# Event times in the second L1 product (the 512-to-256 Strassen–Winograd stage), pair 1: eviction, add and statistics of the first output block

A Trainium2 kernel in Tile, reviewed for correctness before it was run.

## The reference

~~~python
import numpy as np
import jax
import jax.numpy as jnp
def _softmax(x, axis=-1):
    return jax.nn.softmax(x, axis=axis)
def _gelu(x):
    return jax.nn.gelu(x, approximate=True)
def _silu(x):
    return jax.nn.silu(x)
def _sigmoid(x):
    return jax.nn.sigmoid(x)
def _layernorm(x, axis=-1, eps=1e-5):
    m = jnp.mean(x, axis=axis, keepdims=True)
    v = jnp.var(x, axis=axis, keepdims=True)
    return (x - m) / jnp.sqrt(v + eps)
def _scatter_add(tgt, idx, src, axis=0):
    return tgt.at[idx].add(src)
def _segment_sum(src, seg, n):
    return jax.ops.segment_sum(src, seg, n)
kernel_name = 'mk_adj_preln_d4_adj_256_f066d0'
def setup_inputs(seed: int = 0):
    np.random.seed(seed)
    _w = jnp.asarray
    def _rec_inputs():
        import jax
        import jax.numpy as jnp
        _gk = jax.random.key(seed)
        x = -0.000125 + 0.9999 * jax.random.normal(jax.random.fold_in(_gk, 1), (128, 64, 256), jnp.float32)
        _a = jax.random.bernoulli(jax.random.fold_in(_gk, 2), 0.125, (64, 64))
        _a = jnp.logical_or(_a, jnp.swapaxes(_a, -1, -2))
        _a = jnp.logical_or(_a, jnp.eye(64, dtype=bool))
        _af = _a.astype(jnp.float32)
        _af = _af * jax.random.uniform(jax.random.fold_in(_gk, 3), (64, 64), jnp.float32, 0.05, 0.000488281)
        adj = _af
        return x, adj
    x, adj = _rec_inputs()
    def _L0_gnn_setup():
        import jax, jax.numpy as jnp
        import numpy as np
        B, T, D, H = (64, 2048, 256, 256)
        MAX_SKIP = 4
        def _lstm_last(Wih, Whh, bih, bhh, xs):
            N, _, Hd = xs.shape
            bias = bih + bhh
            def step(carry, x_t):
                h, c = carry
                g = x_t @ Wih.T + h @ Whh.T + bias
                i, f, gg, o = jnp.split(g, 4, axis=-1)
                c = jax.nn.sigmoid(f) * c + jax.nn.sigmoid(i) * jnp.tanh(gg)
                h = jax.nn.sigmoid(o) * jnp.tanh(c)
                return ((h, c), None)
            init = (jnp.zeros((N, Hd), xs.dtype), jnp.zeros((N, Hd), xs.dtype))
            (h_last, _), _ = jax.lax.scan(step, init, jnp.swapaxes(xs, 0, 1))
            return h_last
        key = jax.random.key(seed)
        ks = jax.random.split(key, 8)
        s = 0.05
        x = jax.random.normal(ks[0], (B, T, D), jnp.float32)
        adj = jax.random.uniform(ks[1], (T, T), jnp.float32) / T
        Wg0 = jax.random.normal(ks[2], (D, H), jnp.float32) * s
        bg0 = jnp.zeros((H,), jnp.float32)
        Wg1 = jax.random.normal(ks[3], (H, H), jnp.float32) * s
        bg1 = jnp.zeros((H,), jnp.float32)
        Wih = jax.random.normal(ks[4], (MAX_SKIP, 4 * H, H), jnp.float32) * s
        Whh = jax.random.normal(ks[5], (MAX_SKIP, 4 * H, H), jnp.float32) * s
        bih = jax.random.normal(ks[6], (MAX_SKIP, 4 * H), jnp.float32) * s
        bhh = jax.random.normal(ks[7], (MAX_SKIP, 4 * H), jnp.float32) * s
        return dict(x=x, adj=adj, Wg0=Wg0, bg0=bg0, Wg1=Wg1, bg1=bg1, Wih=Wih, Whh=Whh, bih=bih, bhh=bhh)
    _L0_gnn_all = _L0_gnn_setup()
    _L0_gnn_in = {k: v for k, v in _L0_gnn_all.items() if k in ('Wg0', 'bg0', 'Wg1', 'bg1', 'Wih', 'Whh', 'bih', 'bhh', )}
    del _L0_gnn_all
    def _L1_gnn_setup():
        import jax, jax.numpy as jnp
        import numpy as np
        EPS = 1e-05
        def _batchnorm(x, gamma, beta):
            mu = jnp.mean(x, axis=0)
            var = jnp.var(x, axis=0)
            return (x - mu) * jax.lax.rsqrt(var + EPS) * gamma + beta
        key = jax.random.key(seed)
        ks = jax.random.split(key, 4)
        b, n, d, h, o = (32, 2048, 256, 512, 256)
        features = jax.random.normal(ks[0], (b, n, d), dtype=jnp.float32)
        A = jax.random.uniform(ks[1], (n, n), dtype=jnp.float32)
        lim1 = float(np.sqrt(6.0 / (d + h)))
        W1 = jax.random.uniform(ks[2], (h, d), minval=-lim1, maxval=lim1, dtype=jnp.float32)
        b1 = jnp.zeros((h,), jnp.float32)
        lim2 = float(np.sqrt(6.0 / (h + o)))
        W2 = jax.random.uniform(ks[3], (o, h), minval=-lim2, maxval=lim2, dtype=jnp.float32)
        b2 = jnp.zeros((o,), jnp.float32)
        g1 = jnp.ones((h,), jnp.float32)
        be1 = jnp.zeros((h,), jnp.float32)
        g2 = jnp.ones((o,), jnp.float32)
        be2 = jnp.zeros((o,), jnp.float32)
        return {'features': features, 'A': A, 'W1': W1, 'b1': b1, 'g1': g1, 'be1': be1, 'W2': W2, 'b2': b2, 'g2': g2, 'be2': be2}
    _L1_gnn_all = _L1_gnn_setup()
    _L1_gnn_in = {k: v for k, v in _L1_gnn_all.items() if k in ('W1', 'b1', 'g1', 'be1', 'W2', 'b2', 'g2', 'be2', )}
    del _L1_gnn_all
    def _L2_gnn_setup():
        import jax, jax.numpy as jnp
        import numpy as np
        B, J, F_IN, F_OUT = (16384, 17, 256, 256)
        key = jax.random.key(seed)
        k1, k2, k3, k4 = jax.random.split(key, 4)
        gain = 1.414
        bound = gain * np.sqrt(6.0 / (F_IN + F_OUT))
        W = jax.random.uniform(k2, (3, F_IN, F_OUT), dtype=jnp.float32, minval=-bound, maxval=bound)
        stdv = 1.0 / np.sqrt(F_OUT)
        bias = jax.random.uniform(k4, (F_OUT,), dtype=jnp.float32, minval=-stdv, maxval=stdv)
        return {'x': jax.random.normal(k1, (B, J, F_IN), dtype=jnp.float32), 'W': W, 'adj': jax.random.uniform(k3, (J, J), dtype=jnp.float32), 'bias': bias}
    _L2_gnn_all = _L2_gnn_setup()
    _L2_gnn_in = {k: v for k, v in _L2_gnn_all.items() if k in ('W', 'bias', )}
    del _L2_gnn_all
    def _L3_gnn_setup():
        import jax, jax.numpy as jnp
        import numpy as np
        NEG = -1e+30
        key = jax.random.key(seed)
        ks = jax.random.split(key, 4)
        B, T, C = (4, 4096, 256)
        x = jax.random.normal(ks[0], (B, T, C), dtype=jnp.float32)
        adj_mask = jax.random.normal(ks[1], (T, T), dtype=jnp.float32)
        Wqkv = jax.random.normal(ks[2], (C, 3 * C), dtype=jnp.float32) * (1.0 / np.sqrt(C))
        Wo = jax.random.normal(ks[3], (C, C), dtype=jnp.float32) * (1.0 / np.sqrt(C))
        return {'x': x, 'adj_mask': adj_mask, 'Wqkv': Wqkv, 'Wo': Wo}
    _L3_gnn_all = _L3_gnn_setup()
    _L3_gnn_in = {k: v for k, v in _L3_gnn_all.items() if k in ('Wqkv', 'Wo', )}
    del _L3_gnn_all
    return {
        "x": x,
        "adj": adj,
        "L0_gnn_Wg0": _L0_gnn_in["Wg0"],
        "L0_gnn_bg0": _L0_gnn_in["bg0"],
        "L0_gnn_Wg1": _L0_gnn_in["Wg1"],
        "L0_gnn_bg1": _L0_gnn_in["bg1"],
        "L0_gnn_Wih": _L0_gnn_in["Wih"],
        "L0_gnn_Whh": _L0_gnn_in["Whh"],
        "L0_gnn_bih": _L0_gnn_in["bih"],
        "L0_gnn_bhh": _L0_gnn_in["bhh"],
        "L1_gnn_W1": _L1_gnn_in["W1"],
        "L1_gnn_b1": _L1_gnn_in["b1"],
        "L1_gnn_g1": _L1_gnn_in["g1"],
        "L1_gnn_be1": _L1_gnn_in["be1"],
        "L1_gnn_W2": _L1_gnn_in["W2"],
        "L1_gnn_b2": _L1_gnn_in["b2"],
        "L1_gnn_g2": _L1_gnn_in["g2"],
        "L1_gnn_be2": _L1_gnn_in["be2"],
        "L2_gnn_W": _L2_gnn_in["W"],
        "L2_gnn_bias": _L2_gnn_in["bias"],
        "L3_gnn_Wqkv": _L3_gnn_in["Wqkv"],
        "L3_gnn_Wo": _L3_gnn_in["Wo"],
    }
def reference(x, adj, L0_gnn_Wg0, L0_gnn_bg0, L0_gnn_Wg1, L0_gnn_bg1, L0_gnn_Wih, L0_gnn_Whh, L0_gnn_bih, L0_gnn_bhh, L1_gnn_W1, L1_gnn_b1, L1_gnn_g1, L1_gnn_be1, L1_gnn_W2, L1_gnn_b2, L1_gnn_g2, L1_gnn_be2, L2_gnn_W, L2_gnn_bias, L3_gnn_Wqkv, L3_gnn_Wo):
    import jax
    import jax.numpy as jnp
    def _L0_gnn_ref(x, adj, Wg0, bg0, Wg1, bg1, Wih, Whh, bih, bhh):
        import jax, jax.numpy as jnp
        import numpy as np
        B, T, D, H = (64, 2048, 256, 256)
        MAX_SKIP = 4
        def _lstm_last(Wih, Whh, bih, bhh, xs):
            N, _, Hd = xs.shape
            bias = bih + bhh
            def step(carry, x_t):
                h, c = carry
                g = x_t @ Wih.T + h @ Whh.T + bias
                i, f, gg, o = jnp.split(g, 4, axis=-1)
                c = jax.nn.sigmoid(f) * c + jax.nn.sigmoid(i) * jnp.tanh(gg)
                h = jax.nn.sigmoid(o) * jnp.tanh(c)
                return ((h, c), None)
            init = (jnp.zeros((N, Hd), xs.dtype), jnp.zeros((N, Hd), xs.dtype))
            (h_last, _), _ = jax.lax.scan(step, init, jnp.swapaxes(xs, 0, 1))
            return h_last
        h = jax.nn.relu(jnp.einsum('ts,bsh->bth', adj, x @ Wg0 + bg0))
        h = jax.nn.relu(jnp.einsum('ts,bsh->bth', adj, h @ Wg1 + bg1))
        Bv, Tv, Hd = h.shape
        for p in range(1, MAX_SKIP + 1):
            nw = Tv // p
            wins = h[:, :nw * p, :].reshape(Bv * nw, p, Hd)
            last = _lstm_last(Wih[p - 1], Whh[p - 1], bih[p - 1], bhh[p - 1], wins)
            idx = jnp.arange(nw) * p + (p - 1)
            h = h.at[:, idx, :].set(last.reshape(Bv, nw, Hd))
        return h
    def _L1_gnn_ref(features, A, W1, b1, g1, be1, W2, b2, g2, be2):
        import jax, jax.numpy as jnp
        import numpy as np
        EPS = 1e-05
        def _batchnorm(x, gamma, beta):
            mu = jnp.mean(x, axis=0)
            var = jnp.var(x, axis=0)
            return (x - mu) * jax.lax.rsqrt(var + EPS) * gamma + beta
        b, n, d = features.shape
        A_norm = A + jnp.eye(n, dtype=A.dtype)
        deg = jnp.sum(A_norm, axis=0) + jnp.sum(A_norm, axis=1) - jnp.diagonal(A_norm)
        dinv = jax.lax.rsqrt(deg)
        A_hat = A_norm * dinv[:, None] * dinv[None, :]
        agg = jnp.einsum('nm,bmd->bnd', A_hat, features)
        x = agg.reshape(-1, d)
        h = jax.nn.relu(_batchnorm(x @ W1.T + b1, g1, be1))
        out = h @ W2.T + b2
        out = _batchnorm(out, g2, be2)
        return out.reshape(b, n, -1)
    def _L2_gnn_ref(x, W, adj, bias):
        import jax, jax.numpy as jnp
        import numpy as np
        B, J, F_IN, F_OUT = (16384, 17, 256, 256)
        adj_0 = jnp.diag(jnp.diagonal(adj))
        adj_1 = jnp.triu(adj, k=1)
        adj_2 = jnp.tril(adj, k=-1)
        h = jnp.einsum('bjf,kfo->kbjo', x, W)
        out = jnp.einsum('ij,bjo->bio', adj_0, h[0]) + jnp.einsum('ij,bjo->bio', adj_1, h[1]) + jnp.einsum('ij,bjo->bio', adj_2, h[2])
        return out + bias[None, None, :]
    def _L3_gnn_ref(x, adj_mask, Wqkv, Wo):
        import jax, jax.numpy as jnp
        import numpy as np
        NEG = -1e+30
        B, T, C = x.shape
        qkv = x @ Wqkv
        q, k, v = jnp.split(qkv, 3, axis=-1)
        scale = 1.0 / jnp.sqrt(jnp.asarray(C, dtype=x.dtype))
        scores = jnp.einsum('btd,bsd->bts', q, k) * scale + adj_mask
        causal = jnp.tril(jnp.ones((T, T), dtype=bool))
        scores = jnp.where(causal, scores, NEG)
        attn = jax.nn.softmax(scores, axis=-1)
        y = jnp.einsum('bts,bsd->btd', attn, v)
        return y @ Wo
    h = jnp.maximum(_layernorm(x, axis=-1), 0.0)
    x = x + _L0_gnn_ref(h, adj, L0_gnn_Wg0, L0_gnn_bg0, L0_gnn_Wg1, L0_gnn_bg1, L0_gnn_Wih, L0_gnn_Whh, L0_gnn_bih, L0_gnn_bhh)
    h = jnp.maximum(_layernorm(x, axis=-1), 0.0)
    x = x + _L1_gnn_ref(h, adj, L1_gnn_W1, L1_gnn_b1, L1_gnn_g1, L1_gnn_be1, L1_gnn_W2, L1_gnn_b2, L1_gnn_g2, L1_gnn_be2)
    h = jnp.maximum(_layernorm(x, axis=-1), 0.0)
    x = x + _L2_gnn_ref(h, L2_gnn_W, adj, L2_gnn_bias)
    h = jnp.maximum(_layernorm(x, axis=-1), 0.0)
    x = x + _L3_gnn_ref(h, adj, L3_gnn_Wqkv, L3_gnn_Wo)
    return x
~~~

## The kernel before

This version gave wrong values:

~~~text
output 0 (128, 64, 256): relative error 3.089e-01 (under 2e-2 is asked for); farthest at (24, 0, 130): -7.0923333168029785 for 0.559992790222168
~~~

Parts that the change does not touch are left out, as marked.

~~~python
from contextlib import ExitStack
import concourse.bass as bass
import concourse.tile as tile
from concourse import mybir
from concourse.bass import ts
from concourse.masks import make_identity
from concourse._compat import with_exitstack
F32 = mybir.dt.float32
AF = mybir.ActivationFunctionType
ALU = mybir.AluOpType
AX = mybir.AxisListType
P = 128
EPS = 1e-5
NEG = -1e30
@with_exitstack
def kernel_body(ctx: ExitStack, tc: tile.TileContext, a: dict, out: bass.AP):
    nc = tc.nc
    x = a["x"]
    B, T, D = x.shape
    NT = B * T
    KC = D // P
    SUP = 512
    NS = NT // SUP
    Q = SUP // P
    GRP = 2048
    NG = NT // GRP
    GB = GRP // T
    SG = GRP // SUP
    H1 = a["W1T"].shape[1]
    HC = H1 // P
    NL = a["WihT"].shape[0]
    G4 = a["WihT"].shape[2]
    NM = G4 // P
# ... lines 34 to 38 left out
    const = ctx.enter_context(tc.tile_pool(name="const", bufs=1))
    lns = ctx.enter_context(tc.tile_pool(name="lns", bufs=3))
    dram = ctx.enter_context(tc.tile_pool(name="dram", bufs=1, space=bass.MemoryType.DRAM))
    hpool = ctx.enter_context(tc.tile_pool(name="hpool", bufs=1))
    sums_of = ctx.enter_context(tc.tile_pool(name="sums_of", bufs=1, reuse_waits="tile"))
    lstm = ExitStack()
    lwb = lstm.enter_context(tc.tile_pool(name="lwb", bufs=1))
    def other_end(name, bufs):
        scope = ExitStack()
        return scope, scope.enter_context(tc.tile_pool(name=name, bufs=bufs, side="right"))
# ... lines 49 to 52 left out
    def new_banks(**n):
# ... lines 54 to 56 left out
        for name, bufs in n.items():
            scope = ExitStack()
            banks[name] = scope, scope.enter_context(tc.tile_pool(
                name=name, bufs=bufs, space=bass.MemoryType.PSUM, reuse_waits="tile"))
    def bank(pool="psum"):
        return banks[pool][1].tile([P, 512], F32, tag="ps", name="ps")
    new_banks(psum=8)
    def load_const(name, src, shape, pool=const, queue=nc.sync):
        t = pool.tile(shape, F32, tag=name, name=name)
# ... lines 66 to 73 left out
    ident = const.tile([P, P], F32, tag="ident", name="ident")
    make_identity(nc, ident)
    ones = first.tile([P, P], F32, tag="ones", name="ones")
    nc.gpsimd.memset(ones, 1.0)
    mhalf = const.tile([P, 8], F32, tag="mhalf", name="mhalf")
    nc.gpsimd.memset(mhalf, -0.5)
    eps = const.tile([P, 1], F32, tag="eps", name="eps")
    nc.gpsimd.memset(eps, EPS)
    def block_diag(name, src):
        t = first.tile([P, P], F32, tag=name, name=name)
# ... lines 84 to 90 left out
    warm = const.tile([P, 1], F32, tag="warm", name="warm")
    nc.scalar.activation(warm, mhalf[:, 0:1], AF.Relu)
    con = {}
    def more_constants():
        con["wg1p"] = weight("wg1p", a["Wg1"], first)
        con["wg1"] = first.tile([P, 7, P], F32, tag="wg1", name="wg1")
# ... lines 97 to 104 left out
        con["w1"] = hlast.tile([P, 7, 2, P], F32, tag="w1", name="w1")
# ... lines 106 to 109 left out
    lbias = const.tile([P, NL, NM], F32, tag="lbias", name="lbias")
    rs_col = const.tile([P, 1], F32, tag="rs_col", name="rs_col")
    rsb = first.tile([P, D], F32, tag="rsb", name="rsb")
    rs_row = first.tile([P, P], F32, tag="rs_row", name="rs_row")
    ahT = const.tile([P, P], F32, tag="ahT", name="ahT")
    deg = const.tile([P, 4], F32, tag="deg", name="deg")
    parts = first.tile([P, 4, P], F32, tag="parts", name="parts")
    parts_d = dram.tile([P, 4, P], F32, tag="parts_d", name="parts_d")
# ... lines 118 to 123 left out
    def adjacencies():
        nc.vector.tensor_add(lbias, con["bih"], con["bhh"])
        yield
        scr = first.tile([P, P], F32, tag="scr", name="scr")
# ... lines 128 to 139 left out
    def degrees():
        dd = first.tile([P, P], F32, tag="dd", name="dd")
# ... lines 142 to 159 left out
    def norm_of(pool, src):
        st = pool.tile([P, Q, 6], F32, tag="ln_st", name="ln_st")
        mv = pool.tile([P, Q, 2], F32, tag="ln_mv", name="ln_mv")
        rn = pool.tile([P, 2, Q], F32, tag="ln_rn", name="ln_rn")
# ... lines 164 to 175 left out
    def layernorm_relu(pool, src, tag="ln_h", bufs=None):
        rn = norm_of(pool, src)
        h = pool.tile([P, Q, D], F32, tag=tag, name=tag, bufs=bufs)
        normalize_relu(h, src, rn)
        return h
    def aggregate(pool, h, mT, tag, bufs=None):
        g = pool.tile([P, KC, SUP], F32, tag=tag, name=tag, bufs=bufs)
# ... lines 183 to 187 left out
        return g
    def to_token_major(src, add, dst):
        for q2 in range(0, Q, 2):
            p_ = bank().rearrange("p (q d) -> p q d", q=2)
            for q in range(2):
                for c in range(KC):
                    nc.tensor.transpose(p_[:, q, ts(c, P)], src(c, q2 + q), ident)
            nc.vector.tensor_add(dst[:, q2 : q2 + 2, :], add[:, q2 : q2 + 2, :], p_)
    hT = [(hpool if g < NG - 1 else hlast).tile([P, KC, GRP], F32, tag=f"hT{g}", name=f"hT{g}")
          for g in range(NG)]
# ... lines 198 to 214 left out
    OF = (None, A11, A12, S4, A22, S1, S2, S3)
    def load_lstm(src, tag, pool):
        w = pool.tile([P, 7, 4, P], F32, tag=tag, name=tag)
# ... lines 218 to 228 left out
    GATES = (("i", 0, AF.Sigmoid), ("g", 2, AF.Tanh), ("f", 1, AF.Sigmoid), ("o", 3, AF.Sigmoid))
    ROUND, HALF = 10.0, SUP // 2
    with tc.tile_pool(name="pa", bufs=2) as pa, tc.tile_pool(name="pax", bufs=3) as pax:
        events, wih0, made = [], [], []
        def graph_part(s):
# ... lines 234 to 236 left out
            def load():
                v["xt"] = pax.tile([P, Q, D], F32, tag="xt", name="xt")
                for part in ([slice(q, q + 1) for q in range(Q)] if s < 2 else [slice(0, Q)]):
                    nc.sync.dma_start(v["xt"][:, part, :], x_r[s, :, part, :])
            def new_norm():
                v["st"] = pa.tile([P, Q, 6], F32, tag="ln_st", name="ln_st", bufs=3)
                v["mv"] = pa.tile([P, Q, 2], F32, tag="ln_mv", name="ln_mv", bufs=3)
                v["rn"] = pa.tile([P, 2, Q], F32, tag="ln_rn", name="ln_rn", bufs=3)
                v["h"] = pa.tile([P, Q, D], F32, tag="ln_h", name="ln_h")
            def stats(q):
                nc.vector.bn_stats(v["st"][:, q, :], v["xt"][:, q, :])
                nc.vector.bn_aggr(v["mv"][:, q, :], v["st"][:, q, :])
# ... lines 249 to 258 left out
            def aggregate0(g, h, c):
                if c == 0:
                    v[g] = pa.tile([P, KC, SUP], F32, tag=g, name=g)
# ... lines 262 to 273 left out
            def weighed(k):
                if k == 0:
                    v["h1"] = pa.tile([P, Q, D], F32, tag="h1", name="h1")
# ... lines 277 to 283 left out
            def sums(k):
                if k == 0:
                    v["t"] = pa.tile([P, 4, HALF], F32, tag="t", name="t")
# ... lines 287 to 296 left out
            def begun(o, n, name):
                if name == "c":
                    v["h2"] = pa.tile([P, KC, SUP], F32, tag="h2", name="h2")
                nc.vector.scalar_tensor_tensor(
                    v["h2"][:, o, ts(n, HALF)].rearrange("p (q n) -> p q n", q=2),
                    rs_row[:, None, :].to_broadcast([P, 2, P]), con["bg1"][:, o : o + 1],
                    v["q", name].rearrange("p (q n) -> p q n", q=2), op0=ALU.mult, op1=ALU.add)
            def add(o, n, name):
                h2 = v["h2"][:, o, ts(n, HALF)]
                nc.vector.tensor_add(h2, h2, v["q", name])
            def direct(o):
                p_ = bank()
                if o == 0:
                    v["h2"] = pa.tile([P, KC, SUP], F32, tag="h2", name="h2")
# ... lines 311 to 313 left out
                nc.vector.scalar_tensor_tensor(
                    v["h2"][:, o, :].rearrange("p (q n) -> p q n", q=Q), bcast_q(rs_row),
                    con["bg1"][:, o : o + 1], p_.rearrange("p (q n) -> p q n", q=Q),
                    op0=ALU.mult, op1=ALU.add)
                relu2(o)
            def relu2(o):
# ... lines 320 to 324 left out
            if s == 0:
                halves = ((slice(0, 2), -9.1), (slice(2, 4), -7.4))
                at(-10, new_norm)
                for q in range(Q):
                    at(-9.8 + 0.6 * q, stats, q)
            else:
                halves = ((slice(0, 4), -11.9),)
                at(-15.2, new_norm)
                for q in range(Q):
                    at((-15.1, -14.5, -13.1, -12.5)[q], stats, q)
            for qs, t in halves:
                at(t, root, qs)
# ... lines 337 to 362 left out
            at(late + 0.5, begun, 0, 0, "c")
            at(late + 0.9, add, 0, 0, "a")
            at(late + 2.3, begun, 1, 1, "b")
            at(late + 2.7, begun, 0, 1, "a")
            at(late + 4.0, add, 0, 1, "b")
            at(late + 4.4, add, 1, 1, "a")
            at(late + 5.0, relu2, 0)
            at(late + 6.6, begun, 1, 0, "a")
# ... lines 371 to 396 left out
    x1d = [dram.tile([P, Q, D], F32, tag=f"x1d{s}", name=f"x1d{s}") for s in range(NS)]
# ... lines 398 to 405 left out
    class First:
        def __init__(self, s, pool="psum"):
            self.s, self.v, self.pool = s, firsts[s], pool
        def load(self):
            self.v["xt"] = pb[0].tile([P, Q, D], F32, tag="xt", name="xt")
            nc.sync.dma_start(self.v["xt"], x_r[self.s])
        def turn(self, k):
            v = self.v
            if k == 0:
                v["h"] = pb[0].tile([P, Q, D], F32, tag="h", name="h")
# ... lines 416 to 430 left out
        def stats(self, q):
            v = self.v
            if q == 0:
                v["st"] = lns.tile([P, Q, 6], F32, tag="ln_st", name="ln_st")
                v["mv"] = lns.tile([P, Q, 2], F32, tag="ln_mv", name="ln_mv")
                v["rn"] = lns.tile([P, 2, Q], F32, tag="ln_rn", name="ln_rn")
# ... lines 437 to 448 left out
        def agg(self, c):
            v = self.v
            if c == 0:
                v["ag"] = pb[0].tile([P, KC, SUP], F32, tag="ag", name="ag")
# ... lines 453 to 458 left out
    lg = lstm.enter_context(tc.tile_pool(name="lg", bufs=1, reuse_waits="tile"))
    lh1 = lstm.enter_context(tc.tile_pool(name="lh1", bufs=1, reuse_waits="tile"))
    even_state = ExitStack()
    lh0 = even_state.enter_context(tc.tile_pool(name="lh0", bufs=1, reuse_waits="tile"))
# ... lines 463 to 481 left out
    def input_sums(st, j):
        b = [[cols(blk, c, st["p"], j) for c in range(KC)] for blk in st["blk"]]
        t = st["tx"] = []
        for k in range(4):
            t.append(wide(lg.tile([P, 512], F32, tag=f"tx{k}", name="tx")[:, : st["N"]]))
            yield nc.vector.tensor_sub(t[k], *((b[1][0], b[0][0]), (b[1][1], t[0]),
                                               (b[1][1], b[1][0]), (b[0][1], t[1 % len(t)]))[k])
    def state(st, n, h_of_o, last, j):
# ... lines 490 to 495 left out
        if n == 0:
            st["h"] = st["pool"].tile([P, 2, KC, 512], F32, tag="h", name="h")
        nc.vector.tensor_mul(st["h"][:, n, :, : st["N"]], o[:, n, :, : st["N"]],
                             tanh_c[:, n, :, : st["N"]])
    def state_sums(st, engine):
        N = st["N"]
        t = st["th"] = (lh0 if st["pool"] is lh0 else sums_of).tile([P, 3, 512], F32, tag="th", name="th")
# ... lines 503 to 507 left out
    def gate(t0, st, j, l, w, gi, fn):
        N = st["N"]
# ... lines 510 to 528 left out
        def new():
            r["G"] = lg.tile([P, 2, KC, 512], F32, tag="gate", name="gate", bufs=5)
        def act(n, hc, bank_=None):
            m = gi * KC + hc
            to = r["G"][:, :, hc, :N] if n is None else slot(n, hc)
            nc.scalar.activation(to, r[bank_][:, :N] if bank_ else to, fn,
                                 bias=lbias[:, l, m : m + 1])
        def add(n, hc, bank_):
            nc.vector.tensor_add(slot(n, hc), slot(n, hc), r[bank_][:, :N])
        def copy(op, n, hc, bank_):
# ... lines 539 to 543 left out
        at(t0 + 2, copy, nc.scalar.copy, 0, 0, "a")
        at(t0 + 3.1, add, 0, 0, "c")
        at(t0 + 4, copy, nc.vector.tensor_copy, 1, 1, "b")
        at(t0 + 6, copy, nc.scalar.copy, 1, 0, "a")
        at(t0 + 10, add, 1, 1, "a")
        at(t0 + 11, act, 1, 1)
        at(t0 + 12, add, 1, 0, "b")
        at(t0 + 13.2, act, None, 0)
        at(t0 + 14.2, act, 0, 1, "a")
# ... lines 553 to 560 left out
    def step(t0, st, j, last, l, w, short_next):
# ... lines 562 to 571 left out
        if j == 0:
            def new_cell():
                st["c"] = st["pool"].tile([P, 2, KC, 512], F32, tag="cell", name="cell")
# ... lines 575 to 631 left out
    def make_room():
        even_state.close()
        odd_weights.close()
        pb.append(front.enter_context(tc.tile_pool(name="pb", bufs=3, side="right",
                                                   reuse_waits="tile")))
    def ag_sums(i, k, engine=nc.gpsimd):
        (b11, b21), (b12, b22) = ([firsts[2 * i + n]["ag"][:, c, :] for c in range(KC)]
                                  for n in range(2))
        if k == 0:
            if i == 0:
                t = sums_of.tile([P, 3, 512], F32, tag="th", name="T")
# ... lines 643 to 645 left out
    def begin(s, t_load, t_turn=None, t_stats=None, t_relu=None, t_agg=None):
        f = First(s)
        def turned():
# ... lines 649 to 651 left out
            f.store()
        def stats():
            for q in range(Q):
                f.stats(q)
            f.root()
        def relus():
            for q in range(Q):
                f.relu(q)
        def aggs():
            for c in range(KC):
                f.agg(c)
                f.agged(c, nc.vector.tensor_copy)
        for when, fn in ((t_load, f.load), (t_turn, turned), (t_stats, stats), (t_relu, relus), (t_agg, aggs)):
            if when:
                at(t + when, fn)
# ... lines 667 to 677 left out
    def bn_coeffs(pool, co, stats, c0, c1, prm, name):
        n = c1 - c0
        mv = pool.tile([P, n, 2], F32, tag=f"{name}mv{c0}", name=f"{name}mv")
        for c in range(n):
            nc.vector.bn_aggr(mv[:, c, :], stats[:, c0 + c, :, :].rearrange("p s k -> p (s k)"))
        scale, shift, v = (co[:, k, c0:c1] for k in range(3))
        nc.vector.tensor_scalar_add(v, mv[:, :, 1], EPS)
# ... lines 685 to 688 left out
    def bn_coeffs1(c):
        mv = lns.tile([P, 2], F32, tag=f"bn1mv{c}", name="bn1mv", bufs=1)
# ... lines 691 to 697 left out
    co1 = const.tile([P, 3, HC], F32, tag="co1", name="co1")
    co2 = const.tile([P, 3, KC], F32, tag="co2", name="co2")
    spare = ctx.enter_context(tc.tile_pool(name="spare", bufs=1, reuse_waits="tile"))
    hbuf = [spare.tile([P, KC, GRP], F32, tag="hS", name="hS"), *hT]
    with tc.tile_pool(name="pz", bufs=1, reuse_waits="tile") as pz:
        w2 = pz.tile([P, 7, 2, P], F32, tag="w2", name="w2")
# ... lines 704 to 707 left out
        zb = [pz.tile([P, HC - KC, SUP], F32, tag=f"z{s}", name=f"z{s}") for s in range(NS)]
        st1 = pz.tile([P, HC, NS, 6], F32, tag="st1", name="st1")
        st2 = pz.tile([P, KC, NS, 6], F32, tag="st2", name="st2")
# ... lines 711 to 713 left out
        GATE = 8.7
        B = GATE * (NS - 2)
# ... lines 716 to 718 left out
        def half(i, g):
            t0, r = GATE * (2 * i + g), {}
            z = {(n, o): zslot(2 * i + n, 2 * g + o) for n in range(2) for o in range(2)}
            def product(name, j):
# ... lines 723 to 727 left out
                t1, t2, t4 = firsts[0]["t"]
                x_ = (b11, b21, b22, t4, t1, t2, b12)[j - 1]
                nc.tensor.matmul(r[name], con["w1"][:, OF[j], g, :], x_, start=new,
                                 stop=(name, j) in (("a", 4), ("b", 3), ("c", 2)), skip_group_check=True)
            def evict(n, o, name):
                m = 2 * g + o
                nc.scalar.activation(z[n, o], r[name], AF.Identity, bias=con["bn1"][:, 0, m : m + 1])
            def add(n, o, name):
                nc.vector.tensor_add(z[n, o], z[n, o], r[name])
            def stats(n, o):
                nc.vector.bn_stats(st1[:, 2 * g + o, 2 * i + n, :], z[n, o])
            end = i == NS // 2 - 1
            if end:
                t0 = B + 6.02 * g
            late_a = 6.02 if g else 6.9
            for t, name, j in (((0, "c", 2), (1.72, "a", 1), (2.58, "b", 5), (3.44, "a", 6), (4.3, "b", 3),
                                (5.16, "a", 7), (late_a, "a", 4)) if end else
                               ((0, "c", 2), (1.72, "a", 1), (3.46, "b", 5), (4.32, "a", 6),
                                (6.07, "b", 3), (6.93, "a", 7), (GATE + 0.86, "a", 4))):
                at(t0 + t, product, name, j)
            for t, fn, n, o, name in (((2.6, evict, 0, 0, "a"), (3.3, add, 0, 0, "c"),
                                       (3.45, evict, 1, 1, "b"), (4.35, evict, 1, 0, "a"),
                                       (5.2, add, 1, 0, "b"), (6.02, add, 1, 1, "a"),
                                       (late_a + 0.9, evict, 0, 1, "a")) if end else
                                      ((2.75, evict, 0, 0, "a"), (3.5, add, 0, 0, "c"),
                                       (4.5, evict, 1, 1, "b"), (5.35, evict, 1, 0, "a"),
                                       (7.1, add, 1, 0, "b"), (7.95, add, 1, 1, "a"),
                                       (GATE + 1.9, evict, 0, 1, "a"))):
                at(t0 + t, fn, n, o, name)
            for t, n, o in (((4.0, 0, 0), (7.3, 1, 0), (8.1 - 0.2 * g, 1, 1), (8.6, 0, 1)) if end else
                            ((5.5, 0, 0), (9.0, 1, 0), (9.7, 1, 1), (GATE + 2.9, 0, 1))):
                at(t0 + t, stats, n, o)
            if end:
                at(t0 + (7.9 if g else 7.35), bn_coeffs1, 2 * g)
                at(t0 + 9.2, bn_coeffs1, 2 * g + 1)
        for i in range(NS // 2):
            for g in range(2):
                half(i, g)
            for k, t in enumerate((-4.3, 0.9, 2.2, 3.5) if i else ()):
                at(GATE * 2 * i + t, ag_sums, i, k, nc.vector if i == NS // 2 - 1 else nc.gpsimd)
        for s in range(2, NS):
            f, t0 = First(s, "rest"), GATE * s
            for c in range(KC):
                at(t0 - 2 * GATE + (2.58, 7.8)[c], f.agg, c)
                at(t0 - 2 * GATE + (3.6, 8.8)[c], f.agged, c)
            t2 = t0 - 3 * GATE
            for q in range(Q if s > 2 else 0):
                at(t2 + 7.1 + 0.6 * q, f.relu, q)
            if s <= 3:
                continue
            if s > 4:
                at(t0 - 6 * GATE + 9.2, f.load)
            t1 = t0 - 4 * GATE
            for k in range(2):
                at(t1 + 5.19 + 0.02 * k, f.turn, k)
                at(t1 + 6.3 + 0.6 * k, f.turned, k)
                at(t1 + 7.0 + 1.3 * k, f.added, k)
            at(t1 + 8.3, f.store)
            for q in range(Q):
                at(t2 + (1.7, 2.3, 4.2, 4.8)[q], f.stats, q)
            at(t2 + 5.4, f.root)
        tp, early = [], []
        def second_product(i):
            slot = 1.72
            t0 = B + 10.32 + slot * (7.0 * i - 1.5 if i > 1 else (-1, 5.5)[i])
            tt, banks = {}, {}
            def z(n, c):
                return zslot(2 * i + n, c)
            def relu(n, c, shared=False):
                if shared:
                    nc.vector.tensor_scalar(z(n, c), z(n, c), co1[:, 0, c : c + 1],
                                            co1[:, 1, c : c + 1], op0=ALU.mult, op1=ALU.add)
                    nc.vector.tensor_scalar_max(z(n, c), z(n, c), 0.0)
                else:
                    nc.scalar.activation(z(n, c), z(n, c), AF.Relu, bias=co1[:, 1, c : c + 1],
                                         scale=co1[:, 0, c : c + 1])
            def sum_of(name, k):
                if name == "T1" and k == 0 and i < 2:
                    if i == 0 and not early:
                        e = pb[0].tile([P, Q, D], F32, tag="xt", name="early")
                        early.append(e.rearrange("p (n q) d -> p n (q d)", n=2))
                    return early[0][:, i]
                if name not in tt:
                    tt[name] = tp[0].tile([P, 2, SUP], F32, tag=name, name=name)
                return tt[name][:, k]
            def sums(name, k, engine):
                b11, b21, b12, b22 = (z(n, 2 * k + c) for n in range(2) for c in range(2))
                if name == "T1":
                    engine.tensor_sub(sum_of("T1", k), b12, b11)
                elif name == "T3":
                    engine.tensor_sub(b12, b22, b12)
                elif name == "T2":
                    engine.tensor_add(sum_of("T2", k), b12, b11)
                else:
                    engine.tensor_sub(sum_of("T4", k), b21, sum_of("T2", k))
            def product(name, j, ks=(0, 1)):
                new = name not in banks
                if new:
                    banks[name] = bank("gates" if i % 2 else "rest")
                for k in ks:
                    x_ = (z(0, 2 * k), z(0, 2 * k + 1), z(1, 2 * k + 1), sum_of("T4", k) if j == 4 else None,
                          sum_of("T1", k) if j == 5 else None, sum_of("T2", k) if j == 6 else None,
                          z(1, 2 * k))[j - 1]
                    nc.tensor.matmul(banks[name], w2[:, OF[j], k, :], x_, start=(new and k == 0),
                                     stop=(k == 1), skip_group_check=True)
            def evict(to, o, name):
                nc.scalar.activation(to, banks[name], AF.Identity, bias=con["bn2"][:, 0, o : o + 1])
            def add(to, src, name):
                nc.vector.tensor_add(to, src, banks[name])
            def y(n, o):
                return yslot(2 * i + n, o)
            def stats(n, o):
                nc.vector.bn_stats(st2[:, o, 2 * i + n, :], y(n, o))
            def at(t, fn, *args):
                events.append((t0 + slot * t, len(events), fn, args))
            def at_us(t, fn, *args):
                events.append((B + t, len(events), fn, args))
            if i < 2:
                for t, name, j in (((12.9, "a", 1), (13.76, "b", 5), (14.6, "c", 2)) if i == 0 else
                                   ((15.5, "a", 1), (16.3, "c", 2), (17.2, "b", 5))):
                    at_us(t, product, name, j, (0,))
                for t, n, c in (((11.0, 0, 0), (11.8, 1, 0), (13.0, 0, 1), (17.0, 0, 2), (17.6, 0, 3),
                                 (18.5, 1, 2), (19.3, 1, 3)) if i == 0 else
                                ((14.4, 0, 0), (15.2, 0, 1), (16.0, 1, 0), (20.9, 0, 3), (21.6, 0, 2),
                                 (23.5, 1, 2), (24.3, 1, 1), (25.1, 1, 3))):
                    at_us(t, relu, n, c)
                if i == 0:
                    at_us(17.4, relu, 1, 1, True)
                for t, name, k in (((12.6, "T1", 0), (18.4, "T3", 0), (19.0, "T2", 0), (19.6, "T1", 1),
                                    (20.2, "T3", 1), (20.5, "T2", 1), (21.4, "T4", 0), (22.0, "T4", 1))
                                   if i == 0 else
                                   ((16.7, "T1", 0), (24.9, "T3", 0), (25.5, "T2", 0), (26.1, "T4", 0))):
                    at_us(t, sums, name, k, nc.vector)
                if i == 1:
                    for t, name in ((24.3, "T1"), (25.9, "T3"), (27.2, "T2"), (28.5, "T4")):
                        at_us(t, sums, name, 1, nc.gpsimd)
                for t, name, j in (((18.06, "a", 1), (18.92, "c", 2), (19.78, "b", 5)) if i == 0 else
                                   ((22.4, "c", 2), (23.2, "a", 1), (25.8, "b", 5))):
                    at_us(t, product, name, j, (1,))
                at_us((20.1, 24.2)[i], evict, y(0, 0), 0, "a")
                at_us((20.85, 25.3)[i], add, y(0, 0), y(0, 0), "c")
                at_us((22.6, 26.6)[i], stats, 0, 0)
                at_us((22.1, 26.8)[i], evict, y(1, 1), 1, "b")
                at_us((22.8, 30.1)[i], lambda: evict(sum_of("T2", 0), 0, "a"))
                at(7 if i == 0 else 5, product, "a", 6)
            else:
                for k, (n, c) in enumerate(((0, 1), (0, 3), (0, 0), (0, 2), (1, 0), (1, 2), (1, 1), (1, 3))):
                    at(-4 + 0.5 * k if i == 2 else (-6.3, -5.8, -5.3, -4.4, -3.9, -3.4, -2.4, -1.9)[k],
                       relu, n, c)
                for k, engine in enumerate((nc.vector, nc.gpsimd)):
                    for name, t in (("T1", -0.7 if i == 2 else -2.8), ("T3", 0.1), ("T2", 0.6), ("T4", 1.6)):
                        at(t, sums, name, k, engine)
                for t, name, j in ((0, "c", 2), (1, "a", 1), (3, "b", 5), (5, "a", 6)):
                    at(t, product, name, j)
                at(2.2, evict, y(0, 0), 0, "a")
                at(3.1, add, y(0, 0), y(0, 0), "c")
                at(3.6, stats, 0, 0)
                at(4, evict, y(1, 1), 1, "b")
                at(6, lambda: evict(sum_of("T2", 0), 0, "a"))
            for t, name, j in ((9, "a", 7), (11, "b", 3), (13, "a", 4)):
                at(t, product, name, j)
            at(10, lambda: add(y(1, 1), y(1, 1), "a"))
            at(10.5, stats, 1, 1)
            at(12, lambda: add(y(1, 0), sum_of("T2", 0), "b"))
            at(12.5, stats, 1, 0)
            at(14.2, lambda: evict(y(0, 1), 1, "a"))
            at(15, stats, 0, 1)
        def emit(until):
            now = [e for e in events if e[0] < until]
            events[:] = [e for e in events if e[0] >= until]
            for _, _, fn, args in sorted(now, key=lambda e: e[:2]):
                fn(*args)
        for i in range(NS // 2):
            second_product(i)
        emit(B + 18.0)
        front.close()
        last.close()
        late = ctx.enter_context(tc.tile_pool(name="late", bufs=1, side="right", reuse_waits="tile"))
        adj4 = load_const("adj4", parts_d, [P, 4, P], late)
        adj3, smask = adj4[:, 0:3, :], adj4[:, 3, :]
        wl2 = [weight(f"wl2_{k}", a["W"][k], late) for k in range(3)]
        bl2 = row_bcast("bl2", a["bias"], D, late)
        wqk = late.tile([P, KC, D], F32, tag="wqk", name="wqk")
        aqk = late.tile([P, 7, P], F32, tag="aqk", name="aqk")
        wvo = late.tile([P, KC, D], F32, tag="wvo", name="wvo")
        wqkv = weight("wqkv", a["Wqkv"], late)
        wo = weight("wo", a["Wo"], late)
        with tc.tile_pool(name="tp", bufs=2, reuse_waits="tile") as tp_:
            tp.append(tp_)
            emit(1e9)
        new_banks(psum=8)
        bn_coeffs(lns, co2, st2, 0, KC, con["bn2"], "bn2")
        wT = late.tile([P, 3 * KC, D], F32, tag="wT", name="wT")
        for k in range(3):
            p_ = bank().rearrange("p (d c) -> p d c", d=KC)
            for d in range(KC):
                for c in range(KC):
                    nc.tensor.transpose(p_[:, d, ts(c, P)], wqkv[:, c, ts(k * KC + d, P)], ident)
            nc.scalar.copy(wT[:, k * KC : (k + 1) * KC, :], p_)
        def weight_product(left, right, to):
            p_ = bank().rearrange("p (c m) -> p c m", c=KC)
            for c in range(KC):
                for d in range(KC):
                    nc.tensor.matmul(p_[:, c, :], wT[:, left * KC + d, ts(c, P)], right[:, d, :],
                                     start=(d == 0), stop=(d == KC - 1))
            nc.scalar.copy(to, p_)
        weight_product(0, wT[:, KC : 2 * KC, :], wqk)
        for o in range(2):
            for c in range(2):
                nc.gpsimd.tensor_copy(aqk[:, 2 * o + c, :], wqk[:, c, ts(o, P)])
        weight_sums(aqk)
    PERIOD, HALF = 52.5, SUP // 2
    NP = NS // 2
    with tc.tile_pool(name="pc", bufs=2, reuse_waits="tile") as pc, \
            tc.tile_pool(name="pc1", bufs=1, reuse_waits="tile") as pc1:
        events = []
        def rest(s, at, only_pair, t_T, t_n, t_G, t_W, t_h, t_QH, t_S, t_soft, t_E, t_O, end):
            first_, v = s == 0, {}
            y = [yslot(s, c) for c in range(KC)]
            def two(p_):
                return p_.rearrange("p (q d) -> p q d", q=2)
            def q2s(k):
                return slice(2 * k, 2 * k + 2)
            def load():
                v["x1"] = pc.tile([P, Q, D], F32, tag="x1", name="x1")
                nc.sync.dma_start(v["x1"], x1d[s])
            def affine(c):
                nc.vector.tensor_scalar(y[c], y[c], co2[:, 0, c : c + 1], co2[:, 1, c : c + 1],
                                        op0=ALU.mult, op1=ALU.add)
            def turn(k):
                if k == 0:
                    v["x2"] = pc.tile([P, Q, D], F32, tag="x2", name="x2", bufs=3)
                v["T"] = two(bank())
                for q in range(2):
                    for c in range(KC):
                        nc.tensor.transpose(v["T"][:, q, ts(c, P)], y[c][:, ts(2 * k + q, P)], ident)
            def turned(k):
                nc.vector.tensor_add(v["x2"][:, q2s(k)], v["x1"][:, q2s(k)], v["T"])
            def norm(src, tag, halves, t_rows, t_relu):
                def new():
                    v["st"] = pc.tile([P, Q, 6], F32, tag="ln_st", name="ln_st", bufs=4)
                    v["mv"] = pc.tile([P, Q, 2], F32, tag="ln_mv", name="ln_mv", bufs=4)
                    v["rn"] = pc.tile([P, 2, Q], F32, tag="ln_rn", name="ln_rn", bufs=4)
                    v[tag] = pc.tile([P, Q, D], F32, tag=tag, name=tag)
                def stats(q):
                    nc.vector.bn_stats(v["st"][:, q, :], v[src][:, q, :])
                    nc.vector.bn_aggr(v["mv"][:, q, :], v["st"][:, q, :])
                def root(qs):
                    rn = v["rn"][:, 0, qs]
                    nc.vector.tensor_scalar_add(rn, v["mv"][:, qs, 1], EPS)
                    nc.gpsimd.tensor_tensor(rn, rn, mhalf[:, : qs.stop - qs.start], ALU.pow)
                def shift(qs):
                    nc.vector.scalar_tensor_tensor(v["rn"][:, 1, qs], v["mv"][:, qs, 0], -1.0,
                                                   v["rn"][:, 0, qs], op0=ALU.mult, op1=ALU.mult)
                def relu(q):
                    nc.scalar.activation(v[tag][:, q, :], v[src][:, q, :], AF.Relu,
                                         bias=v["rn"][:, 1, q : q + 1], scale=v["rn"][:, 0, q : q + 1])
                at(t_rows[0] - 0.01, new)
                for q in range(Q):
                    at(t_rows[q // 2] + 0.6 * (q % 2), stats, q)
                for k, qs in enumerate((q2s(0), q2s(1)) if halves else (slice(0, Q),)):
                    at(t_relu[k] - 1.5, root, qs)
                    at(t_relu[k] - 0.1, shift, qs)
                    for q in range(qs.start, qs.stop):
                        at(t_relu[k] + 0.6 * (q - qs.start), relu, q)
            def biased(q):
                nc.gpsimd.tensor_add(v["x2"][:, q, :], v["x2"][:, q, :], bl2)
            def graphs3(c, k):
                if "ag" not in v:
                    v["ag"] = pc.tile([P, KC, 3, SUP], F32, tag="ag3", name="ag3")
                half = [bank()[:, : 6 * T].rearrange("p (q k n) -> p q k n", q=2, k=3)
                        for _ in range(2)]
                for q in range(2):
                    for b in range(2):
                        r = slice(b * T, (b + 1) * T)
                        nc.tensor.matmul(half[b][:, q], v["h2"][r, 2 * k + q, ts(c, P)], adj3[r, :, r],
                                         start=True, stop=True)
                for b in range(2):
                    copy = nc.vector.tensor_copy if b else nc.scalar.copy
                    to = v["ag"][:, c, :, 2 * k * P : (2 * k + 2) * P]
                    copy(to.rearrange("p k (q n) -> p q k n", q=2)[:, :, :, b * T : (b + 1) * T], half[b])
# ... lines 1009 to 1015 left out
            def weighed(k):
                if k == 0:
                    v["x3"] = pc.tile([P, Q, D], F32, tag="x3", name="x3", bufs=4)
                nc.vector.tensor_add(v["x3"][:, q2s(k)], v["x2"][:, q2s(k)], v["W"])
            def h3(c):
                if c == 0:
                    v["h3T"] = pc.tile([P, KC, SUP], F32, tag="h3T", name="h3T")
# ... lines 1023 to 1030 left out
            def qsum(k):
                if k == 1:
                    v["t"] = sums_of.tile([P, 3, 512], F32, tag="th", name="tq").rearrange(
# ... lines 1034 to 1039 left out
            def qproduct(name, j):
# ... lines 1041 to 1043 left out
                if "qk" not in v:
                    v["qk"] = pc1.tile([P, KC, SUP], F32, tag="qk", name="qk")
# ... lines 1046 to 1052 left out
            def qdirect(o):
                if o == 0:
                    v["qk"] = pc1.tile([P, KC, SUP], F32, tag="qk", name="qk")
# ... lines 1056 to 1060 left out
            def hv(q):
                if q == 0:
                    v["hw"] = pc.tile([P, Q, D], F32, tag="hw", name="hw")
# ... lines 1064 to 1076 left out
            def masked():
                v["sc"] = pc1.tile([P, Q, P], F32, tag="sc", name="sc")
                nc.vector.scalar_tensor_tensor(v["sc"], v["S"].rearrange("p (q n) -> p q n", q=Q),
                                               D ** -0.5, bcast_q(smask), op0=ALU.mult, op1=ALU.add)
            def largest():
                v["mx"] = pc.tile([P, 3, Q], F32, tag="mx", name="mx")
# ... lines 1083 to 1086 left out
            def turn_e(qs):
                if qs.start == 0:
                    v["eT"] = pc1.tile([P, SUP], F32, tag="eT", name="eT")
# ... lines 1090 to 1101 left out
            def attended(k):
                for q in range(2 * k, 2 * k + 2):
                    nc.vector.scalar_tensor_tensor(v["x3"][:, q, :], v["O", k][:, q % 2, :],
                                                   v["mx"][:, 2, q : q + 1], v["x3"][:, q, :],
                                                   op0=ALU.mult, op1=ALU.add)
                if end:
                    nc.sync.dma_start(out_r[s, :, q2s(k)], v["x3"][:, q2s(k)])
# ... lines 1109 to 1184 left out
def kernel(x, adj, L0_gnn_Wg0, L0_gnn_bg0, L0_gnn_Wg1, L0_gnn_bg1, L0_gnn_Wih, L0_gnn_Whh,
# ... lines 1186 to 1207 left out
    for name, v in laid.items():
        v = np.ascontiguousarray(v)
        arrays[f"in_{name}_dram"] = v
        aps[name] = nc.dram_tensor(f"in_{name}_dram", v.shape, mybir.dt.from_np(v.dtype),
                                   kind="ExternalInput").ap()
    out = nc.dram_tensor("out_dram", x.shape, F32, kind="ExternalOutput").ap()
# ... lines 1214 to 1218 left out
~~~

## The change

The kernel emits each pair's seven block products, evictions and sums in order of a hand-set time, and the second product writes its outputs over spent hidden-activation slots. For pair 1 the change delays the eviction of `y(0, 0)`, its add and its `bn_stats`. The eviction now follows the sums that still read the slot it overwrites, and still comes before the next product accumulates into bank `"a"`.

~~~diff
--- before.py
+++ after.py
@@ -863,11 +863,11 @@
                         at_us(t, sums, name, 1, nc.gpsimd)
                 for t, name, j in (((18.06, "a", 1), (18.92, "c", 2), (19.78, "b", 5)) if i == 0 else
                                    ((22.4, "c", 2), (23.2, "a", 1), (25.8, "b", 5))):
                     at_us(t, product, name, j, (1,))
-                at_us((20.1, 24.2)[i], evict, y(0, 0), 0, "a")
-                at_us((20.85, 25.3)[i], add, y(0, 0), y(0, 0), "c")
-                at_us((22.6, 26.6)[i], stats, 0, 0)
+                at_us((20.1, 25.6)[i], evict, y(0, 0), 0, "a")
+                at_us((20.85, 26.2)[i], add, y(0, 0), y(0, 0), "c")
+                at_us((22.6, 26.9)[i], stats, 0, 0)
                 at_us((22.1, 26.8)[i], evict, y(1, 1), 1, "b")
                 at_us((22.8, 30.1)[i], lambda: evict(sum_of("T2", 0), 0, "a"))
                 at(7 if i == 0 else 5, product, "a", 6)
             else:
~~~

## The check

The check is the build for the chip, then a run in the instruction-level simulator with its race detector on. The run must end, and the outputs must be finite and agree with the reference within bounds. The ways it can end:

A. it passes
B. a data race: two accesses to the same memory (SBUF, PSUM or DRAM) that nothing orders, a PSUM bank conflict among them
C. a semaphore race: a wait that different increments can meet, or an increment or clear that is not ordered with a wait and can change what the wait sees
D. deadlock or hang: instructions wait on each other for ever, whether the build finds the cycle, the simulator stops, or the run times out
E. NaN or inf turns up in an output or on the way
F. wrong values: finite, but they differ from the reference by more than the check allows
G. a read of memory that was never written or still holds another tile's data, or an access out of bounds
H. the build refuses the kernel: no space, an operand or instruction that the hardware rules do not allow, or a check of the builder such as low-precision accumulation
I. the chip stops the program with an error

## The review, before the run

**How order arises.** `emit` sorts by `e[:2]`, that is time and then append index, and calls the functions. Tile derives its dependencies from that order. A misplaced time can therefore give ordered but wrong arithmetic, not a race.

**The slot behind y(0,0), pair 1.** The `yslot` body is not shown. Y outlives pool `pz`, so it must sit in `hbuf`, which also holds half of z. The generic schedule fits `y(0,0)` over `z(0,0)` and `y(1,1)` over `z(0,1)`.
- Readers of `z(0,0)`: `a1` at 15.5, `T1` at 16.7, `T2` at 25.5.
- The old eviction at 24.2 came before `T2`, so `T2` added output values instead of activations.
- That spoils P6 and P4, and so every block of pair 1 except `y(0,0)`. The reported worst point agrees: batch 24 is token 1536, so s=3.
- At 25.6 the eviction follows `T2`. This fault is closed.

**Bank "a", pair 1.** `a1` is complete at 23.2. `t0` is B+19.78, so `a6` is at 28.38. The eviction at 25.6 lies between them. The add of `"c"` at 26.2 follows `c2` at 22.4, and the statistics at 26.9 follow the add. Safe.

**Other pair 1 writes.**
- `y(1,1)` at 26.8 follows `T4` k=0 at 26.1 and `b5` at 25.8.
- `T2` slot 0 is reused at 30.1, after `a6` and before `a7` at 35.26.
- The k=1 sums on GpSimd follow their relus.

**Pair 0.** `T2` at 19.0, eviction at 20.1, `a6` at 20.64, `T4` at 21.4, `y(1,1)` at 22.1. Safe.

**Later pairs.** `T2` at 0.6, `T4` at 1.6, evictions at 2.2 and 4; `b3` at 11 comes before the writes at 12 and 14.2. Safe.

**Space, slots, deadlock.** No tile is added. The `"c"` bank is held 0.9 longer, while pair 3 asks for its first bank at B+43.86. The `early` tile is last read at 17.2, before `front.close()` at 18. Every dependency points backwards in emission order.

**Coefficients.** `bn_coeffs1` runs at B+7.35, 9.2, 13.92 and 15.22. The first relus of the four channels are at 11.0, 13.0, 17.0 and 17.6. Safe.

**Least trust: the last pair of the first product, `half(7, 1)`.** It is untouched by the change but feeds everything after it.
- The code has `late_a = 6.02 if g else 6.9`, with product `(late_a, "a", 4)` and eviction entry `(6.02, add, 1, 1, "a")`.
- For g=1 both events get exactly `t0 + 6.02`, so the append index decides. The product loop runs before the eviction loop, so P4 is emitted first.
- Bank `"a"` must hold P1+P6+P7 when `add(1, 1, "a")` reads it, because z(1,1) = P5+P1+P6+P7. P4 belongs only to z(0,1).
- The PSUM page of the Trainium skill says a matmul without `first_mm` adds wherever the written bit is set. The ordered read therefore sees P1+P6+P7+P4.
- For g=0 the add at 6.02 precedes 6.9, and in the ordinary pairs 7.95 precedes `GATE + 0.86` = 9.56. Only this case ties.

The damage is hidden chunk 3 of s=15, batches 120–127. P4 is comparable in size to z. A rough estimate gives about 0.25 of extra output variance there against a true 0.45, or about 0.7 RMS after normalisation over 1/16 of the tokens. That is near 0.12 relative error overall, well above 2e-2.

The earlier report does not rule this out. The `T2` fault had larger errors at s=3 and would hide this one. A rough variance estimate gives about 0.29 for the `T2` fault alone and about 0.315 for both, against 0.309 reported.

The remaining doubt is the body of the outer `at`, which is not shown. The local `at` and `at_us` both use `len(events)` as the second key, so the same is likely.

Chances: A 0.20, B 0.02, C 0.01, D 0.02, E 0.01, F 0.71, G 0.02, H 0.01, I 0.00.

Forecast: F

## The result

The version gave wrong values.

~~~text
output 0 (128, 64, 256): relative error 1.226e-01 (under 2e-2 is asked for); farthest at (124, 45, 30): 3.3410234451293945 for -0.8357247710227966
~~~

## The repair

A later version passed the same check. Against the failing version:

~~~diff
--- before.py
+++ after.py
@@ -733,19 +733,19 @@
                 m = 2 * g + o
                 nc.scalar.activation(z[n, o], r[name], AF.Identity, bias=con["bn1"][:, 0, m : m + 1])
             def add(n, o, name):
                 nc.vector.tensor_add(z[n, o], z[n, o], r[name])
             def stats(n, o):
                 nc.vector.bn_stats(st1[:, 2 * g + o, 2 * i + n, :], z[n, o])
             end = i == NS // 2 - 1
             if end:
                 t0 = B + 6.02 * g
-            late_a = 6.02 if g else 6.9
+            late_a = 6.1 if g else 6.9
             for t, name, j in (((0, "c", 2), (1.72, "a", 1), (2.58, "b", 5), (3.44, "a", 6), (4.3, "b", 3),
                                 (5.16, "a", 7), (late_a, "a", 4)) if end else
                                ((0, "c", 2), (1.72, "a", 1), (3.46, "b", 5), (4.32, "a", 6),
                                 (6.07, "b", 3), (6.93, "a", 7), (GATE + 0.86, "a", 4))):
                 at(t0 + t, product, name, j)
             for t, fn, n, o, name in (((2.6, evict, 0, 0, "a"), (3.3, add, 0, 0, "c"),
                                        (3.45, evict, 1, 1, "b"), (4.35, evict, 1, 0, "a"),
                                        (5.2, add, 1, 0, "b"), (6.02, add, 1, 1, "a"),
                                        (late_a + 0.9, evict, 0, 1, "a")) if end else
~~~

## Why

**The fault.** It lies in `half(i, g)` of the first product, for the last pair and g = 1, in lines the change did not touch. Four lines make it:
- `late_a = 6.02 if g else 6.9`
- the product entry `(late_a, "a", 4)`
- the eviction entry `(6.02, add, 1, 1, "a")`
- `for _, _, fn, args in sorted(now, key=lambda e: e[:2]):`

With g = 1 both events get `t0 + 6.02`, the same float. The second sort key then decides. Where `at` is visible, in `second_product`, that key is `len(events)`. The loop that registers products stands before the loop that registers evictions and adds, so P4 is emitted before the add.

**The arithmetic.** Bank `"a"` collects P1 (1.72), P6 (3.44), P7 (5.16) and then P4. The block products need:
- z(1,0): P1+P6, evicted at 4.35, plus bank `"b"`;
- z(1,1): P5, evicted at 3.45, plus P1+P6+P7 from bank `"a"`;
- z(0,1): P1+P6+P7+P4, evicted at `late_a + 0.9`.

`start=new` is false for P4, so that matmul accumulates into the bank. The add emitted after it reads P1+P6+P7+P4, and z(1,1) carries an extra P4. z(0,1) stays right, because it wants P4.

Tile orders the read after the write it follows in emission order. The access is ordered, the memory written and the values finite, so only the comparison with the reference can object.

**The message.** NS = 8192/512 = 16, so the last pair is i = 7. There z(1,1) belongs to s = 2·7 + 1 = 15 and to hidden chunk m = 2·1 + 1 = 3. Each s holds 512/64 = 8 batches, so s = 15 is batches 120 to 127, and the farthest point is in batch 124. `stats(1, 1)`, at `t0 + 7.9`, also reads the spoiled block, so chunk 3's batchnorm coefficients are off for every token, though the bad data is one supertile of sixteen.

**What the change did.** It moved pair 1's `evict` of `y(0, 0)` from 24.2 to 25.6, after the `T2` sum at 25.5. The error fell from 3.089e-01 to 1.226e-01, and the farthest point left batch 24 (s = 3). It removed one fault of two. The repair is printed against the version that has these times and leaves them in place, and that version passes.

**The repair.** It is one line: `late_a = 6.1 if g else 6.9`. P4 now sorts after the add at 6.02, so the add reads P1+P6+P7. The matmul must then wait for that read of its bank. The eviction of z(0,1) moves with `late_a` from 6.92 to 7.0, which is still after P4 and before its statistics at 8.6. That shift has no part in the cure. The repair cures the arithmetic; it silences nothing. The correctness still rests on the order of two numbers, with no explicit dependency between them.

**Not settled.** The body of the outer `at` is among the lines left out, so the tie-break there is inferred; the repair's success supports it. No run gives the error by supertile or separates the direct damage from the batchnorm shift. How much of the first version's 3.089e-01 came from this fault is not shown.

## On a chip

It would give the same kind of wrong values on a chip, with no error raised. The emission order is fixed in the code when the kernel is built, and the PSUM page of the Trainium skill says a matmul without `first_mm` adds where the written bit is set and that a synchronised read in mid-group is allowed. No chip run is shown.

## The review in hindsight

The forecast was right, and the cause named is the one the repair removes. The deciding step was "For g=1 both events get exactly `t0 + 6.02`, so the append index decides", followed by the check that z(1,1) must not contain P4. It was reached by going on past the changed lines, all of which the review had closed with numbers.

It also asked whether the older, larger error could hide a second fault, and predicted batches 120–127. The report's farthest point is in batch 124.

One flaw is small: the step from "about 0.7 RMS" over a sixteenth of the tokens to "near 0.12" does not state the output scale it divides by. 0.7 spread over a sixteenth alone gives 0.175. The figure agrees with the 1.226e-01 measured, but a reader cannot rebuild it from the text.

## What to carry to other kernels

Where a schedule sorts events by a hand-set time, look for equal times among events that touch the same buffer, and work out which the tie-break emits first. For a PSUM bank read in mid-accumulation, list the products that each reader needs and check that the next product comes strictly after that reader. When a change repairs one wrong value, check the untouched stages as well: a larger error can hide a smaller one, and the position of the farthest point can show which block of the data to trace back through the stages.
